# A change to a kernel

A Trainium2 kernel in raw Bass. Each change is traced through the code before it is run; then its result is given, and at the end why.

## The inputs

The reference program's inputs, by name, type and shape:

~~~text
x: float32 [2, 512, 1024]
ctx_4096: float32 [2, 1024, 1024]
g_xattn: float32 [1]
g_ffn: float32 [1]
L0_xattn_x1_scale: float32 [1]
L0_xattn_x1_zp: float32 [1]
L0_xattn_x2_scale: float32 [1]
L0_xattn_x2_zp: float32 [1]
L0_ffn_router_w: float32 [1024, 16]
L0_ffn_router_b: float32 [16]
L0_ffn_router_bias: float32 [16]
L0_ffn_ew1: float32 [16, 1024, 256]
L0_ffn_eb1: float32 [16, 256]
L0_ffn_ew2: float32 [16, 1024, 256]
L0_ffn_eb2: float32 [16, 256]
L0_ffn_ew3: float32 [16, 256, 1024]
L0_ffn_eb3: float32 [16, 1024]
L0_ffn_sw1: float32 [1024, 512]
L0_ffn_sb1: float32 [512]
L0_ffn_sw2: float32 [1024, 512]
L0_ffn_sb2: float32 [512]
L0_ffn_sw3: float32 [512, 1024]
L0_ffn_sb3: float32 [1024]
~~~

## The kernel

This version passes the check below. Parts that the changes do not touch are left out, as marked.

~~~python
import concourse.bass as bass
from concourse import mybir
from contextlib import ExitStack
F32, F16, I32, I16 = mybir.dt.float32, mybir.dt.float16, mybir.dt.int32, mybir.dt.int16
ALU = mybir.AluOpType
ACT = mybir.ActivationFunctionType
AX = mybir.AxisListType.X
P = 128
B, S, D = 2, 512, 1024
KC = D // P
NT = B * S // P
TB = NT // B
E, INTER = 16, 256
GROUPS = 4
SI = 2 * INTER
SC = SI // P
HC = INTER // P
TOPK = 2
SLOTS = TOPK
XLINKS = 3 + NT
QMAX = 255.0
HALF = 128.0
XS = 16.0
WS = 16.0
HS = 0.25
UPS = XS * WS
# ... lines 27 to 29 left out
def build(nc, x, ctx_in, g_xattn, g_ffn, x1_scale, x1_zp, x2_scale, x2_zp, router_w, router_b, router_bias,
# ... lines 31 to 35 left out
    with es:
        def sb(name, shape, dt):
            return es.enter_context(nc.sbuf_tensor(name, shape, dt))
        sems = {}
        def sem(name):
            sems[name] = es.enter_context(nc.semaphore(name))
            return sems[name]
        X = sb("X", [P, NT, D], F32)
# ... lines 44 to 46 left out
        rows = sb("rows", [P, 2, D], F32)
        areaQ = sb("areaQ", [P, 3072], F32)
        wrow = sb("wrow", [P, 2, 2 * D], F16)
        areaW = sb("areaW", [P, 8192], F32)
        SW3 = sb("SW3", [P, 2, SC, D], F16)
# ... lines 52 to 58 left out
        XT = view(areaT, 0, 8192, F16, "p (h k t) -> p h k t", h=2, k=KC)
        Q2 = view(area2, 0, 4096, F16, "p (k n) -> p k n", k=KC)
        Q1T = view(areaQ, 0, 2048, F16, "p (j k t) -> p j k t", j=TB, k=KC)
        QB = view(areaQ, 2048, 1024, F16, "p (a n) -> p a n", a=2)
        CTX0 = view(areaT, 0, 8192, F32, "p (k n) -> p k n", k=KC)
        SW = view(areaW, 0, 8192, F16, "p (h c k n) -> p h c k n", h=2, c=2 * SC, k=KC)
        HT = view(areaH, 0, 2048, F16, "p (h c t) -> p h c t", h=2, c=SC)
        W12F = ring[:, :, :].rearrange("p a n -> p (a n)").rearrange("p (k n) -> p k n", k=KC)
        W3F = [ring[:, 2 * j:2 * j + 2, :] for j in range(SLOTS)]
        W12S = [view(a, 0, 4096, F16, "p (h k n) -> p h k n", h=2, k=KC) for a in (area2, areaW)]
        W3S = [view(areaW, 4096 + 2048 * j, 2048, F16, "p (h c n) -> p h c n", h=2, c=HC) for j in range(SLOTS)]
        W3X = view(areaW, 0, 2048, F16, "p (h c n) -> p h c n", h=2, c=HC)
        HX = view(areaW, 2048, 2048, F16, "p (h c t) -> p h c t", h=2, c=HC)
# ... lines 72 to 81 stand in the diff
        RW = sb("RW", [P, KC, 2, E], F16)
        rb = sb("rb", [P, 2, E], F32)
        sbT = sb("sbT", [P, 2, SC], F32)
        sc6 = sb("sc6", [P, 8], F32)
        sc1 = sb("sc1", [6, 1], F32)
        scx = sb("scx", [6, P], F32)
        cf = sb("cf", [P, 16], F32)
        stats = sb("stats", [P, NT, 12], F32)
        mv = sb("mv", [P, NT, 2], F32)
        lnA = sb("lnA", [P, NT], F32)
        lnB = sb("lnB", [P, NT], F32)
# ... lines 93 to 97 left out
        idh = sb("idh", [P, P], F16)
        onesh = sb("onesh", [P, P], F16)
# ... lines 100 to 108 left out
        PS = es.enter_context(nc.psum_tensor("PS", [P, 8, 512], F32))
        def bank16(b):
            return PS[:, b, :].bitcast(F16).rearrange("p (k t) -> p k t", k=KC)
# ... lines 112 to 127 left out
        seen = small(E // 2, dt=F16)
        m16 = small(E)
        CE, spread = lg, t1
        sA = small(8 + E)
        sB = small(8 + E)
        GR = view(areaQ, 1024, 2048, F32, "p (j b t) -> p j b t", j=SLOTS, b=B)
# ... lines 134 to 139 stand in the diff
        DN_BANK = (6, 0, 2, 4, 6, 0, 2, 4)
        WROW = [wrow[:, i % 2, :] for i in range(NT)]
        for q in range(2):
            WROW[2 + q] = SW3[:, 0, 2 * q:2 * q + 2, :].rearrange("p a n -> p (a n)")
            WROW[TB + 2 + q] = ring[:, q, :].bitcast(F16)
        x_in = [sem(f"x_in{i}") for i in range(NT)]
        ring_in = [sem(f"ring_in{i}") for i in range(4)]
        c0_in = [sem(f"c0_in{i}") for i in range(KC)]
        small_in, bias_in = sem("small_in"), sem("bias_in")
        sc_wide, sc_T, sc_rdy = sem("sc_wide"), sem("sc_T"), sem("sc_rdy")
        consts, ident_rdy, v_chain = sem("consts"), sem("ident_rdy"), sem("v_chain")
# ... lines 151 to 158 stand in the diff
        r1_done = sem("r1_done")
        at_done, at_read = sem("at_done"), sem("at_read")
        ln_xs, ln_hi, ln_lo = sem("ln_xs"), sem("ln_hi"), sem("ln_lo")
        tk_T, tk_hi, tk_lo = sem("tk_T"), sem("tk_hi"), sem("tk_lo")
        rw_hi, rw_lo = sem("rw_hi"), sem("rw_lo")
        su_done, su_silu, su_hf, su_hi, su_lo = sem("su_done"), sem("su_silu"), sem("su_hf"), sem("su_hi"), sem("su_lo")
        sd_done, sd_read = sem("sd_done"), sem("sd_read")
        lg_done, lg_read, lg_sub, lg_exp = sem("lg_done"), sem("lg_read"), sem("lg_sub"), sem("lg_exp")
        m_rdy, cnt_done, el_rdy = sem("m_rdy"), sem("cnt_done"), sem("el_rdy")
        gate_rdy, gate_T, gateT_rdy, gd_out, g_in = sem("gate_rdy"), sem("gate_T"), sem("gateT_rdy"), sem("gd_out"), sem("g_in")
        s3_in, b3_in, eb_in = sem("s3_in"), sem("b3_in"), [sem("eb_in0"), sem("eb_in1")]
        w12_in, w12_hi, w12_lo = [sem(f"w12_in{q}") for q in range(4)], sem("w12_hi"), sem("w12_lo")
        w3_in, w3_hi, w3_lo = [sem("w3_in0"), sem("w3_in1")], sem("w3_hi"), sem("w3_lo")
        eu_done, eu_silu, eu_gated = sem("eu_done"), sem("eu_silu"), sem("eu_gated")
        eu_hf, eu_hi, eu_lo = sem("eu_hf"), sem("eu_hi"), sem("eu_lo")
        dn_done, y_rdy, y_out, rows_fin = sem("dn_done"), sem("y_rdy"), sem("y_out"), sem("rows_fin")
        further, x_chain = sem("further"), sem("x_chain")
        xw_in, xw_hi, xw_lo = [sem(f"xw_in{q}") for q in range(4)], sem("xw_hi"), sem("xw_lo")
        xw3_in, xw3_hi, xw3_lo = sem("xw3_in"), sem("xw3_hi"), sem("xw3_lo")
        xb_in, xg_rdy, xg_T, xgT_rdy = sem("xb_in"), sem("xg_rdy"), sem("xg_T"), sem("xgT_rdy")
        xgd_out, xg_in = sem("xgd_out"), sem("xg_in")
        xu_done, xu_silu, xu_gated = sem("xu_done"), sem("xu_silu"), sem("xu_gated")
        xu_hf, xu_hi, xu_lo = sem("xu_hf"), sem("xu_hi"), sem("xu_lo")
        xd_done, xd_read = sem("xd_done"), sem("xd_read")
        block = es.enter_context(nc.Block())
        CHUNKS = ([("sw", 0, c) for c in range(2 * SC)] + [("ctx", 1, k) for k in range(KC)]
# ... lines 185 to 191 left out
        def consumed(r):
            kind, b, k = CHUNKS[r]
            if kind == "ctx":
                return c_int, b * KC + k + 1
            if kind == "sw":
                return lo_done(k)
            return sw_lo, SW3_LO + k + 1
        def chosen(eng):
            eng.wait_ge(el_rdy, 1)
# ... lines 201 to 210 stand in the diff
                    sp.wait_ge(*consumed(r - 4))
                if kind == "sw":
                    w = sw1 if k % 2 == 0 else sw2
                    sp.dma_start(ring[:, r % 4, :].rearrange("p (k n) -> p k n", k=KC),
                                 w.rearrange("(k p) n -> p k n", p=P)[:, :, (k // 2) * P:(k // 2 + 1) * P])\
                        .then_inc(ring_in[r % 4], 16)
                    return
                rs = slice(k * P, (k + 1) * P)
                src = ctx_in[b, rs, :] if kind == "ctx" else sw3[rs, :]
# ... lines 220 to 227 stand in the diff
            sp.dma_start(rb[:, 1, :], router_bias.partition_broadcast(P)).then_inc(bias_in, 16)
            sp.dma_start(RW32[:, :, :], router_w.rearrange("(k p) e -> p k e", p=P)).then_inc(bias_in, 16)
            def turn_q1(i):
                sp.wait_ge(x_q, i + 1)
                if i == TB:
                    sp.wait_ge(at_done, TB)
                sp.dma_start_transpose(Q1T[:, i % TB, :, :], QB[:, i % 2, :]).then_inc(q1t_in[i % 2], 16)
            def turn_tokens(i):
                sp.wait_ge(ln_hi, i + 1)
                sp.wait_ge(ln_lo, i + 1)
# ... lines 238 to 315 left out
            for i in range(NT):
                if i < NT - 1:
                    sp.wait_ge(y_rdy, 2 * i + 2)
                    sp.dma_start(out_rows[i * P:(i + 1) * P, :], X[:, i, :]).then_inc(y_out, 16)
                    continue
                for h in range(2):
                    hs = slice(h * 512, (h + 1) * 512)
                    sp.wait_ge(y_rdy, 2 * i + h + 1)
                    sp.dma_start(out_rows[i * P:(i + 1) * P, hs], X[:, i, hs]).then_inc(y_out, 16)
            sp.wait_ge(y_out, 16 * (NT + 1))
        @block.gpsimd
        def _(pool):
            nc.gpsimd.memset(idf[:, :], 0.0).then_inc(consts, 1)
            pool.wait_ge(consts, 1)
            nc.gpsimd.affine_select(out=idf[:, :], in_=idf[:, :], compare_op=ALU.not_equal, fill=1.0, base=0,
                                    pattern=[[-1, P]], channel_multiplier=1).then_inc(ident_rdy, 1)
            nc.gpsimd.memset(idh[:, :], 0.0).then_inc(consts, 1)
            nc.gpsimd.memset(mhalf[:, :], -0.5).then_inc(consts, 1)
            nc.gpsimd.memset(onesh[:, :], 1.0).then_inc(consts, 1)
            pool.wait_ge(consts, 4)
            nc.gpsimd.affine_select(out=idh[:, :], in_=idh[:, :], compare_op=ALU.not_equal, fill=1.0, base=0,
                                    pattern=[[-1, P]], channel_multiplier=1).then_inc(ident_rdy, 1)
            nc.gpsimd.iota(iota[:, :], pattern=[[1, 32]], base=0, channel_multiplier=0,
                           allow_small_or_imprecise_dtypes=True).then_inc(consts, 1)
            nc.gpsimd.iota(desc[:, :], pattern=[[-1, E]], base=E, channel_multiplier=0,
                           allow_small_or_imprecise_dtypes=True).then_inc(consts, 1)
            def rstd(lo, n, tiles):
                pool.wait_ge(mv_rdy, tiles)
                nc.gpsimd.tensor_tensor(lnR[:, lo:lo + n], lnV[:, lo:lo + n], mhalf[:, 0:n], ALU.pow)\
# ... lines 345 to 356 stand in the diff
                pool.wait_ge(g_in, 16)
                pool.wait_ge(eu_silu, u + 1)
                nc.gpsimd.tensor_tensor(SA[:, u % 2, :], SA[:, u % 2, :], GR[:, j, b, :], ALU.mult).then_inc(eu_gated, 1)
            for u in range(8):
# ... lines 361 to 371 left out
        def _(act):
            scalars = (x1_scale, x1_zp, x2_scale, x2_zp, g_xattn, g_ffn)
            for n in range(len(scalars)):
                act.dma_start(sc1[n:n + 1, 0:1], scalars[n].rearrange("(a n) -> a n", a=1)).then_inc(small_in, 16)
            act.wait_ge(consts, 4)
            nc.scalar.activation(cf[:, 13:14], mhalf[:, 0:1], ACT.Silu)
# ... lines 378 to 384 stand in the diff
                                     scale=lnA[:, i:i + 1]).then_inc(x_int, 1)
            def quant_ctx(b, k):
                n = b * KC + k
                if b:
                    arrived(act, RING_AT["ctx", b, k])
                    src = ring[:, RING_AT["ctx", b, k] % 4, :]
                else:
                    act.wait_ge(c0_in[k], 16)
                    src = CTX0[:, k, :]
                if n >= 2:
                    act.wait_ge(q2_rdy, n - 1)
                nc.scalar.activation(QI[:, n % 2, :], src, ACT.Relu, bias=cf[:, 12:13],
                                     scale=cf[:, 2:3]).then_inc(c_int, 1)
            def hi_chunk(kind, k):
                r = RING_AT[kind, 0, k]
                arrived(act, r)
                if kind == "sw":
                    dst = SW[:, 0, k, :, :].rearrange("p k n -> p (k n)")
                else:
                    dst = SW3[:, 0, k, :]
# ... lines 405 to 423 stand in the diff
            def tk_lo_evac(i):
                act.wait_ge(tk_T, 2 * i + 2)
                nc.scalar.activation(XT[:, 1, :, i * P:(i + 1) * P], bank16(1), ACT.Copy).then_inc(tk_lo, 1)
            def su_silu_of(u):
# ... lines 428 to 430 left out
                nc.scalar.activation(SA[:, u % 2, :], PS[:, SU_BANK[u], :], ACT.Silu,
                                     bias=sbT[:, 0, u % SC:u % SC + 1], scale=1.0 / UPS).then_inc(su_silu, 1)
            def su_hi_of(u):
                act.wait_ge(su_hf, u + 1)
                if u == SC:
                    act.wait_ge(sd_done, TB)
                nc.scalar.activation(HT[:, 0, u % SC, :], SA[:, u % 2, :], ACT.Copy, scale=HS / UPS).then_inc(su_hi, 1)
            def small_work():
# ... lines 439 to 455 stand in the diff
                ln_rows(i)
                tk_hi_evac(i)
                tk_lo_evac(i)
                if i >= 2:
                    hi_chunk("sw", i + 2)
            for c in range(6, 8):
                hi_chunk("sw", c)
# ... lines 463 to 471 left out
            for k in range(4):
                quant_ctx(1, k)
            su_silu_of(2)
            quant_ctx(1, 4)
            quant_ctx(1, 5)
            su_hi_of(2)
# ... lines 478 to 483 stand in the diff
            su_hi_of(3)
            hi_chunk("sw3", 2)
            hi_chunk("sw3", 3)
# ... lines 487 to 490 left out
            def split_up_quarter(signal, count, got, j, q):
                act.wait_ge(signal, count)
                ks = slice(2 * q, 2 * q + 2)
                nc.scalar.activation(W12S[j][:, 0, ks, :], W12F[:, ks, :], ACT.Copy, scale=WS).then_inc(got, 1)
            def eu_silu_of(u):
# ... lines 496 to 503 left out
                nc.scalar.activation(SA[:, u % 2, :], PS[:, EU_BANK[u], :], ACT.Silu, bias=ebc[:, j, 0, u % 2:u % 2 + 1],
                                     scale=1.0 / UPS).then_inc(eu_silu, 1)
            def eu_hi_of(u):
                j, b, c = u // 4, u // 2 % 2, u % 2
                act.wait_ge(eu_hf, u + 1)
                nc.scalar.activation(HE[b][:, 0, j * HC + c, :], SA[:, u % 2, :], ACT.Copy, scale=HS / UPS)\
# ... lines 510 to 531 left out
            with act.If(n > SLOTS):
                act.wait_ge(eu_done, 8)
                with act.Fori(SLOTS, n) as a:
# ... lines 535 to 540 left out
                    for u in range(4):
                        act.wait_ge(xu_done, 4 * a - 8 + u + 1)
                        nc.scalar.activation(SA[:, u % 2, :], PS[:, 4 + 2 * (u % 2), :], ACT.Silu,
                                             bias=ebc[:, SLOTS, 0, u % 2:u % 2 + 1], scale=1.0 / UPS).then_inc(xu_silu, 1)
                        act.wait_ge(xu_hf, 4 * a - 8 + u + 1)
                        nc.scalar.activation(HX[:, 0, u % 2, u // 2 * S:(u // 2 + 1) * S], SA[:, u % 2, :], ACT.Copy,
                                             scale=HS / UPS).then_inc(xu_hi, 1)
# ... lines 548 to 553 left out
        def _(dve):
            chain = [0]
            def link(ins):
                chain[0] += 1
                ins.then_inc(v_chain, 1)
                dve.wait_ge(v_chain, chain[0])
            v = nc.vector
            norms = [0]
            def bn(i):
                for h in range(2):
                    ins = v.bn_stats(stats[:, i, 6 * h:6 * h + 6], X[:, i, h * 512:(h + 1) * 512])
                link(ins)
                link(v.bn_aggr(mv[:, i, :], stats[:, i, :]))
                v.tensor_scalar(lnV[:, i:i + 1], mv[:, i, 1:2], EPS, None, ALU.add).then_inc(mv_rdy, 1)
            def coefs(lo, n, scale_ap, scale, off_ap):
                sl = slice(lo, lo + n)
                norms[0] += 1
                dve.wait_ge(rstd_rdy, norms[0])
                link(v.tensor_scalar(lnA[:, sl], lnR[:, sl], scale_ap if scale_ap is not None else scale, None, ALU.mult))
                ins = v.scalar_tensor_tensor(lnB[:, sl], mv[:, sl, 0], -1.0, lnA[:, sl], ALU.mult, ALU.mult)
                if off_ap is None:
                    ins.then_inc(coef2, 1)
                    return
                link(ins)
                v.tensor_scalar(lnB[:, sl], lnB[:, sl], off_ap, None, ALU.add).then_inc(coef1, 1)
            def clamp_x(i):
                dve.wait_ge(x_int, i + 1)
                if i >= 2:
                    dve.wait_ge(q1_T, min(i - 1, TB))
                if i >= TB + 2:
                    dve.wait_ge(q1t_in[i % 2], 16)
                v.tensor_scalar(QB[:, i % 2, :], QI[:, 2 + i % 2, :], QMAX, -HALF, ALU.min, ALU.add).then_inc(x_q, 1)
            def evac_q1(i):
                dve.wait_ge(q1_T, i + 1)
                v.tensor_copy(Q1T[:, i, :, :], bank16(2 + i % 2)).then_inc(q1_rdy, 1)
            def clamp_ctx(b, k):
                dve.wait_ge(c_int, b * KC + k + 1)
# ... lines 591 to 597 stand in the diff
                if k == KC - 1:
                    ins.then_inc(s2_rdy, 1)
                else:
                    link(ins)
            def lo_chunk(kind, k):
                r = RING_AT[kind, 0, k]
                dve.wait_ge(sw_hi, (k if kind == "sw" else 2 * SC + k) + 1)
                if kind == "sw":
                    lo, hi = (SW[:, h, k, :, :].rearrange("p k n -> p (k n)") for h in (1, 0))
                else:
                    lo, hi = SW3[:, 1, k, :], SW3[:, 0, k, :]
                v.scalar_tensor_tensor(lo, ring[:, r % 4, :], WS, hi, ALU.mult, ALU.subtract).then_inc(sw_lo, 1)
            def row_terms(b):
                dve.wait_ge(r1_done, b + 1)
                v.tensor_scalar(r1[:, b * TB:(b + 1) * TB], PS[:, 3, 0:TB], cf[:, 7:8], cf[:, 6:7], ALU.mult, ALU.add)\
                    .then_inc(r1_rdy, 1)
            def shared_biases():
# ... lines 615 to 622 stand in the diff
                    .then_inc(at_read, 1)
                dve.wait_ge(at_read, i + 1)
            def ln2_lo(i):
                dve.wait_ge(ln_xs, i + 1)
                dve.wait_ge(ln_hi, i + 1)
                v.tensor_tensor(WROW[i][:, D:2 * D], rows[:, i % 2, :], WROW[i][:, 0:D], ALU.subtract)\
                    .then_inc(ln_lo, 1)
            def su_gate(u):
                dve.wait_ge(su_silu, u + 1)
                v.scalar_tensor_tensor(SA[:, u % 2, :], PS[:, SU_BANK[u] + 1, :], sbT[:, 1, u % SC:u % SC + 1],
                                       SA[:, u % 2, :], ALU.add, ALU.mult).then_inc(su_hf, 1)
            def su_low(u):
                dve.wait_ge(su_hi, u + 1)
                v.scalar_tensor_tensor(HT[:, 1, u % SC, :], SA[:, u % 2, :], HS / UPS, HT[:, 0, u % SC, :], ALU.mult,
                                       ALU.subtract).then_inc(su_lo, 1)
# ... lines 638 to 640 left out
            def sd_evac(i):
                dve.wait_ge(sd_done, i + 1)
                pb = SD_BANK[i]
                Xi = X[:, i, :].rearrange("p (h n) -> p h n", h=2)
                v.scalar_tensor_tensor(Xi, PS[:, pb:pb + 2, :], cf[:, 11:12], Xi, ALU.mult, ALU.add)\
# ... lines 646 to 721 left out
            def low_down(j):
                for q in range(HC):
                    dve.wait_ge(w3_hi, HC * j + q + 1)
                    v.scalar_tensor_tensor(W3S[j][:, 1, q, :], W3F[j][:, q, :], WS, W3S[j][:, 0, q, :], ALU.mult,
                                           ALU.subtract).then_inc(w3_lo, 1)
            def eu_gate(u):
                j = u // 4
                dve.wait_ge(eu_gated, u + 1)
                v.scalar_tensor_tensor(SA[:, u % 2, :], PS[:, EU_BANK[u] + 1, :], ebu[:, j, u % 2:u % 2 + 1],
                                       SA[:, u % 2, :], ALU.add, ALU.mult).then_inc(eu_hf, 1)
            def eu_low(u):
                j, b, c = u // 4, u // 2 % 2, u % 2
                dve.wait_ge(eu_hi, u + 1)
                v.scalar_tensor_tensor(HE[b][:, 1, j * HC + c, :], SA[:, u % 2, :], HS / UPS, HE[b][:, 0, j * HC + c, :],
                                       ALU.mult, ALU.subtract).then_inc(eu_lo, 1)
            def shared_row():
                dve.wait_ge(s3_in, 16)
                link(v.tensor_scalar(S3, S3, cf[:, 1:2], None, ALU.mult))
            def finish_rows(i):
                dve.wait_ge(ln_hi, i + 1)
                dve.wait_ge(b3_in, 32)
                link(v.scalar_tensor_tensor(X[:, i, :], X[:, i, :], r1[:, i:i + 1], S3, ALU.add, ALU.add))
                link(v.scalar_tensor_tensor(X[:, i, :], B3[0], tgate[:, 0, i:i + 1], X[:, i, :], ALU.mult, ALU.add))
                v.scalar_tensor_tensor(X[:, i, :], B3[1], tgate[:, 1, i:i + 1], X[:, i, :], ALU.mult, ALU.add)\
                    .then_inc(rows_fin, 1)
            def tile_out(i):
                pb = DN_BANK[i]
                for h in range(2):
                    hs = slice(h * 512, (h + 1) * 512)
                    dve.wait_ge(dn_done, 2 * i + h + 1)
                    v.scalar_tensor_tensor(X[:, i, hs], PS[:, pb + h, :], cf[:, 11:12], X[:, i, hs], ALU.mult, ALU.add)\
                        .then_inc(y_rdy, 1)
            dve.wait_ge(x_in[0], 16)
            bn(0)
            dve.wait_ge(small_in, 96)
            v.tensor_copy(scx[:, :], sc1[:, 0:1].to_broadcast([6, P])).then_inc(sc_wide, 1)
# ... lines 758 to 825 stand in the diff
            coefs(TB, 2, cf[:, 3:4], None, sc6[:, 1:2])
            for i in range(TB + 2, NT):
                dve.wait_ge(x_in[i], 16)
                bn(i)
            su_gate(0)
            lo_chunk("sw", 6)
            coefs(TB + 2, 2, cf[:, 3:4], None, sc6[:, 1:2])
            lo_chunk("sw", 7)
            clamp_x(TB)
            clamp_x(TB + 1)
# ... lines 836 to 838 left out
            clamp_ctx(1, 0)
            clamp_x(TB + 2)
            clamp_ctx(1, 1)
            clamp_x(TB + 3)
            for k in range(2, 4):
                clamp_ctx(1, k)
            su_gate(2)
            for k in range(4, 6):
                clamp_ctx(1, k)
            su_low(2)
            for k in range(6, KC):
                clamp_ctx(1, k)
# ... lines 851 to 892 left out
            with dve.If(n > SLOTS):
                with dve.Fori(SLOTS, n) as a:
# ... lines 895 to 906 left out
                    for u in range(4):
                        dve.wait_ge(xu_gated, 4 * a - 8 + u + 1)
                        v.scalar_tensor_tensor(SA[:, u % 2, :], PS[:, 5 + 2 * (u % 2), :], ebu[:, SLOTS, u % 2:u % 2 + 1],
                                               SA[:, u % 2, :], ALU.add, ALU.mult).then_inc(xu_hf, 1)
                        dve.wait_ge(xu_hi, 4 * a - 8 + u + 1)
                        ts = slice(u // 2 * S, (u // 2 + 1) * S)
                        v.scalar_tensor_tensor(HX[:, 1, u % 2, ts], SA[:, u % 2, :], HS / UPS, HX[:, 0, u % 2, ts], ALU.mult,
                                               ALU.subtract).then_inc(xu_lo, 1)
                    for q in range(HC):
                        dve.wait_ge(xw3_hi, 2 * a - 4 + q + 1)
                        v.scalar_tensor_tensor(W3X[:, 1, q, :], W3F[0][:, q, :], WS, W3X[:, 0, q, :], ALU.mult,
                                               ALU.subtract).then_inc(xw3_lo, 1)
                    for i in range(NT):
                        Xi = X[:, i, :].rearrange("p (h n) -> p h n", h=2)
                        dve.wait_ge(xd_done, 8 * a - 16 + i + 1)
                        linked(v.scalar_tensor_tensor(Xi, PS[:, 2 * (i % 2):2 * (i % 2) + 2, :], cf[:, 11:12], Xi, ALU.mult,
                                                      ALU.add))
                        v.scalar_tensor_tensor(X[:, i, :], B3[1], tgate[:, SLOTS, i:i + 1], X[:, i, :], ALU.mult, ALU.add)\
# ... lines 925 to 930 left out
        def _(pe):
            mm = nc.tensor.matmul
            pe.wait_ge(ident_rdy, 1)
            pe.wait_ge(sc_wide, 1)
            nc.tensor.transpose(PS[:, 3, 16:22], scx[:, :], idf[0:6, 0:6]).then_inc(sc_T, 1)
            pe.wait_ge(ident_rdy, 2)
            def transpose_q1(i):
                pe.wait_ge(x_q, i + 1)
                if i >= 2:
                    pe.wait_ge(q1_rdy, i - 1)
                if i == 1:
                    pe.wait_ge(sc_rdy, 1)
                for k in range(KC):
                    last = nc.tensor.transpose(bank16(2 + i % 2)[:, k, :], QB[:, i % 2, k * P:(k + 1) * P], idh[:, :])
# ... lines 945 to 958 stand in the diff
                else:
                    for j in range(2):
                        pe.wait_ge(q1t_in[j], 32)
                    pe.wait_ge(at_read, TB)
                for j in range(TB):
                    for k in range(KC):
                        last = mm(PS[:, 3, j:j + 1], Q1T[:, j, k, :], onesh[:, 0:1], start=(k == 0), stop=(k == KC - 1))
                last.then_inc(r1_done, 1)
            def bias_columns():
                pe.wait_ge(sbr_in, 32)
                nc.tensor.transpose(PS[:, 3, 8:16], sbr[:, :], idf[0:8, 0:8]).then_inc(sb_T, 1)
            def transpose_tokens(i):
# ... lines 971 to 975 left out
                for k in range(KC):
                    last = nc.tensor.transpose(bank16(0)[:, k, :], WROW[i][:, k * P:(k + 1) * P], idh[:, :])
                last.then_inc(tk_T, 1)
                pe.wait_ge(ln_lo, i + 1)
                if i:
                    pe.wait_ge(tk_lo, i)
                for k in range(KC):
                    last = nc.tensor.transpose(bank16(1)[:, k, :], WROW[i][:, D + k * P:D + (k + 1) * P], idh[:, :])
                last.then_inc(tk_T, 1)
            def shared_up(half, c, w, lo=0, hi=S):
                tk = slice(half * S + lo, half * S + hi)
                if half == 0 or c == 3:
                    pe.wait_ge(su_hf, half * SC + (c - 1 if half == 0 else 1))
                if half == 0:
                    pe.wait_ge(*lo_done(2 * c + w))
                for k in range(KC):
                    for n, (wp, xp) in enumerate(((0, 0), (0, 1), (1, 0))):
                        last = mm(PS[:, SU_BANK[half * SC + c] + w, lo:hi], SW[:, wp, 2 * c + w, k, :],
# ... lines 994 to 996 left out
            def first_blocks(i):
# ... lines 998 to 1010 left out
                for c in range(2):
                    for w in range(2):
                        pe.wait_ge(*lo_done(2 * c + w))
                        for k in range(KC):
                            last = mm(PS[:, 4 + 2 * c + w, tk], SW[:, 1, 2 * c + w, k, :], XT[:, 0, k, tk], start=False,
                                      stop=(k == KC - 1))
                    if i == TB - 1:
                        last.then_inc(su_done, 1)
            def shared_down(tile):
                pb, i = SD_BANK[tile], tile % TB
                for h in range(2):
                    hs = slice(h * 512, (h + 1) * 512)
                    for c in range(SC):
                        for n, (hp, wp) in enumerate(((0, 0), (1, 0), (0, 1))):
                            last = mm(PS[:, pb + h, :], HT[:, hp, c, i * P:(i + 1) * P], SW3[:, wp, c, hs],
                                      start=(c == 0 and n == 0), stop=(c == SC - 1 and n == 2))
                last.then_inc(sd_done, 1)
            def router(i):
                o = PS[:, 7, i * 2 * E:(i + 1) * 2 * E]
                for k in range(KC):
                    mm(o, XT[:, 0, k, i * P:(i + 1) * P], RW[:, k, :, :].rearrange("p h e -> p (h e)"),
                       start=(k == 0), stop=False)
                    last = mm(o[:, 0:E], XT[:, 1, k, i * P:(i + 1) * P], RW[:, k, 0, :], start=False,
# ... lines 1034 to 1075 stand in the diff
                first_blocks(i)
            for c in range(2, SC):
                for w in range(2):
# ... lines 1079 to 1096 stand in the diff
                pe.wait_ge(at_read, TB + (1, 2, 3, 1)[i])
                if i == 3:
                    pe.wait_ge(sd_read, 1)
# ... lines 1100 to 1113 left out
            mm(PS[:, 1, 0:E], onesh[:, :], seen, start=True, stop=True).then_inc(cnt_done, 1)
# ... lines 1115 to 1117 left out
            nc.tensor.transpose(PS[0:SLOTS * NT, 1, P:2 * P], gate[:, 0:SLOTS, :].rearrange("p j t -> p (j t)"), idf[:, :])\
# ... lines 1119 to 1122 left out
            def expert_up(u):
                j, b, c = u // 4, u // 2 % 2, u % 2
                if u == 0:
                    pe.wait_ge(su_hf, SC + 3)
                elif u == 1:
                    pe.wait_ge(gateT_rdy, 1)
                elif u == 2:
                    pe.wait_ge(su_hf, SC + 2)
# ... lines 1131 to 1134 left out
                for w in range(2):
                    cs = slice(w * INTER + c * P, w * INTER + (c + 1) * P)
                    for k in range(KC):
                        if k % 2 == 0 and u % 4 == 0 and w == 0:
                            pe.wait_ge(w12_lo, 4 * j + k // 2 + 1)
                        for n, (wp, xp) in enumerate(((0, 0), (0, 1), (1, 0))):
                            last = mm(PS[:, EU_BANK[u] + w, :], W12S[j][:, wp, k, cs], XT[:, xp, k, b * S:(b + 1) * S],
# ... lines 1142 to 1146 left out
            with pe.If(n > SLOTS):
                pe.wait_ge(eu_hf, 8)
                with pe.Fori(SLOTS, n) as a:
# ... lines 1150 to 1152 left out
                    for u in range(4):
                        if u >= 2:
                            pe.wait_ge(xu_hf, 4 * a - 8 + u - 1)
                        for w in range(2):
                            cs = slice(w * INTER + u % 2 * P, w * INTER + (u % 2 + 1) * P)
                            for k in range(KC):
                                for m, (wp, xp) in enumerate(((0, 0), (0, 1), (1, 0))):
                                    last = mm(PS[:, 4 + 2 * (u % 2) + w, :], W12S[0][:, wp, k, cs],
# ... lines 1161 to 1166 left out
                    for i in range(NT):
                        if i >= 2:
                            pe.wait_ge(xd_read, 8 * a - 16 + i - 1)
                        for h in range(2):
                            for c in range(HC):
                                for m, (hp, wp) in enumerate(((0, 0), (1, 0), (0, 1))):
                                    last = mm(PS[:, 2 * (i % 2) + h, :], HX[:, hp, c, i * P:(i + 1) * P],
# ... lines 1174 to 1177 left out
            def tile_down(i):
# ... lines 1179 to 1186 left out
                for h in range(2):
# ... lines 1188 to 1191 left out
                    for s, (ht, q, w3, c) in enumerate(parts):
                        for m, (hp, wp) in enumerate(((0, 0), (1, 0), (0, 1))):
                            last = mm(PS[:, DN_BANK[i] + h, :], ht[:, hp, q, ts], w3[:, wp, c, hs],
# ... lines 1195 to 1221 left out
~~~

## The check

Each version is built for the chip and then run in the instruction-level simulator with its race detector on. The run must end, and the outputs must be finite and agree with the reference within bounds. A version can fail by a data race, a semaphore race, a deadlock, NaN or inf, wrong values, a read of memory that it has not written, or a refusal by the build. The simulator fills memory that was never written with NaN and refuses most reads of bytes that still belong to an earlier tile.

## Change 1, to the kernel above

~~~diff
--- before.py
+++ after.py
@@ -72,10 +72,10 @@
         S3 = wrow[:, 0, :].bitcast(F32)
         QI = sb("QI", [P, 4, D], I16)
         S2 = sb("S2", [P, D], F16)
-        C1 = sb("C1", [P, 2, P], F16)
         sbr = sb("sbr", [8, P], F32)
         B3b = sb("B3b", [P, D], F32)
         B3 = [wrow[:, 1, :].bitcast(F32), B3b[:, :]]
+        CROW = B3b
         ebc = sb("ebc", [P, SLOTS + 1, 2, HC], F32)
         ebu = sb("ebu", [P, SLOTS + 1, HC], F32)
         RW32 = sb("RW32", [P, KC, E], F32)
@@ -134,6 +134,7 @@
         HE = [a[:, :, :].rearrange("p a n -> p (a n)").bitcast(F16).rearrange("p (h q t) -> p h q t", h=2, q=2 * HC)
               for a in (rows, QI)]
         AT_BANK = (0, 4, 6, 2, 0, 2, 4, 6)
+        CROW_BANK = (6, 4)
         SD_BANK = (0, 2, 4, 0)
         SU_BANK = (4, 6, 4, 6, 4, 2, 6, 4)
         EU_BANK = (6, 0, 2, 4, 6, 0, 2, 4)
@@ -151,8 +152,9 @@
         coef1, tanh_rdy, mv_rdy, rstd_rdy = sem("coef1"), sem("tanh_rdy"), sem("mv_rdy"), sem("rstd_rdy")
         var_eps = sem("var_eps")
         x_int, x_q, q1_T, q1_rdy = sem("x_int"), sem("x_q"), sem("q1_T"), sem("q1_rdy")
-        c_int, q2_rdy, s2_rdy, c1_rdy = sem("c_int"), sem("q2_rdy"), sem("s2_rdy"), sem("c1_rdy")
-        r1_rdy, x_r1, coef2 = sem("r1_rdy"), sem("x_r1"), sem("coef2")
+        c_int, q2_rdy, s2_rdy, crow_done = sem("c_int"), sem("q2_rdy"), sem("s2_rdy"), sem("crow_done")
+        r1_rdy, coef2, row_coef = sem("r1_rdy"), sem("coef2"), sem("row_coef")
+        crow_rdy, x0_row, x_row = sem("crow_rdy"), sem("x0_row"), sem("x_row")
         q1t_in, xt_in = [sem("q1t_in0"), sem("q1t_in1")], [sem(f"xt_in{i}") for i in range(TB)]
         sw_hi, sw_lo = sem("sw_hi"), sem("sw_lo")
         sbr_in, sb_T, sbT_rdy = sem("sbr_in"), sem("sb_T"), sem("sbT_rdy")
@@ -201,10 +203,22 @@
             return eng.value_load(nexp[0:1, 0:1], min_val=TOPK, max_val=E)
         @block.sync
         def _(sp):
-            for i in range(TB):
+            def load_tile(i):
                 sp.dma_start(X[:, i, :], x_t[i]).then_inc(x_in[i], 16)
-            for k in range(KC):
+            def load_ctx0(k):
                 sp.dma_start(CTX0[:, k, :], ctx_in[0, k * P:(k + 1) * P, :]).then_inc(c0_in[k], 16)
+            load_tile(0)
+            load_ctx0(0)
+            load_tile(1)
+            for k in range(1, 5):
+                load_ctx0(k)
+            load_tile(2)
+            load_ctx0(5)
+            load_ctx0(6)
+            load_tile(3)
+            load_ctx0(7)
+            sp.dma_start(sbr[0:SC, :], sb1.rearrange("(c p) -> c p", p=P)).then_inc(sbr_in, 16)
+            sp.dma_start(sbr[SC:2 * SC, :], sb2.rearrange("(c p) -> c p", p=P)).then_inc(sbr_in, 16)
             def load_chunk(r):
                 kind, b, k = CHUNKS[r]
                 if r >= 4:
@@ -220,8 +234,6 @@
                 sp.dma_start(ring[:, r % 4, :], src).then_inc(ring_in[r % 4], 16)
             for r in range(4):
                 load_chunk(r)
-            sp.dma_start(sbr[0:SC, :], sb1.rearrange("(c p) -> c p", p=P)).then_inc(sbr_in, 16)
-            sp.dma_start(sbr[SC:2 * SC, :], sb2.rearrange("(c p) -> c p", p=P)).then_inc(sbr_in, 16)
             for i in range(TB, NT):
                 sp.dma_start(X[:, i, :], x_t[i]).then_inc(x_in[i], 16)
             sp.dma_start(rb[:, 0, :], router_b.partition_broadcast(P)).then_inc(bias_in, 16)
@@ -345,12 +357,29 @@
                     .then_inc(rstd_rdy, 1)
             rstd(0, 1, 1)
             rstd(1, 1, 2)
-            rstd(2, 2, TB)
-            for i in range(TB):
+            def add_column_row(i):
+                pool.wait_ge(crow_rdy, i // TB + 1)
+                nc.gpsimd.tensor_tensor(X[:, i, :], X[:, i, :], CROW[:, :], ALU.add).then_inc(x_row, 1)
+            rstd(2, 1, 3)
+            rstd(3, 1, TB)
+            pool.wait_ge(x_int, TB)
+            add_column_row(1)
+            rstd(0, 1, TB + 1)
+            add_column_row(2)
+            rstd(1, 1, TB + 2)
+            add_column_row(3)
+            for i in range(2, TB):
                 rstd(i, 1, TB + i + 1)
             rstd(TB, 2, 2 * TB + 2)
             rstd(TB + 2, 2, 3 * TB)
-            for i in range(TB, NT):
+            pool.wait_ge(x_int, NT)
+            add_column_row(TB)
+            add_column_row(TB + 1)
+            rstd(TB, 1, 3 * TB + 1)
+            add_column_row(TB + 2)
+            rstd(TB + 1, 1, 3 * TB + 2)
+            add_column_row(TB + 3)
+            for i in range(TB + 2, NT):
                 rstd(i, 1, 2 * TB + i + 1)
             def gate_unit(u):
                 j, b = u // 4, u // 2 % 2
@@ -378,7 +407,7 @@
             act.wait_ge(sc_rdy, 1)
             nc.scalar.activation(cf[:, 0:2], sc6[:, 4:6], ACT.Tanh).then_inc(tanh_rdy, 1)
             def quant_x(i):
-                act.wait_ge(coef1, (1, 2, 3, 3, 4, 4, 5, 5)[i])
+                act.wait_ge(coef1, (1, 2, 3, 4, 5, 5, 6, 6)[i])
                 if i >= 2:
                     act.wait_ge(x_q, i - 1)
                 nc.scalar.activation(QI[:, 2 + i % 2, :], X[:, i, :], ACT.Relu, bias=lnB[:, i:i + 1],
@@ -405,19 +434,26 @@
                 nc.scalar.activation(dst, ring[:, r % 4, :], ACT.Copy, scale=WS).then_inc(sw_hi, 1)
             def ln_rows(i):
                 act.wait_ge(coef2, i + 1)
-                if i >= 2:
-                    act.wait_ge(ln_lo, i - 1)
-                nc.scalar.activation(rows[:, i % 2, :], X[:, i, :], ACT.Identity, bias=lnB[:, i:i + 1],
-                                     scale=lnA[:, i:i + 1]).then_inc(ln_xs, 1)
                 if i in (TB, TB + 1):
                     act.wait_ge(tk_T, 2 * TB)
                 if i >= TB + 2:
                     act.wait_ge(sw_lo, SW3_LO + SC)
                 nc.scalar.activation(WROW[i][:, 0:D], X[:, i, :], ACT.Identity, bias=lnB[:, i:i + 1],
                                      scale=lnA[:, i:i + 1]).then_inc(ln_hi, 1)
-            def evac_q1(i):
-                act.wait_ge(q1_T, i + 1)
-                nc.scalar.activation(Q1T[:, i, :, :], bank16(2 + i % 2), ACT.Copy).then_inc(q1_rdy, 1)
+                if i >= 2:
+                    act.wait_ge(ln_lo, i - 1)
+                nc.scalar.activation(rows[:, i % 2, :], X[:, i, :], ACT.Identity, bias=lnB[:, i:i + 1],
+                                     scale=lnA[:, i:i + 1]).then_inc(ln_xs, 1)
+            def column_row(b):
+                pb = CROW_BANK[b]
+                act.wait_ge(crow_done, b + 1)
+                act.wait_ge(row_coef, 1)
+                if b == 0:
+                    act.wait_ge(x0_row, 1)
+                else:
+                    act.wait_ge(x_row, TB - 1)
+                nc.scalar.activation(CROW[:, :].rearrange("p (h n) -> p h n", h=2), PS[:, pb:pb + 2, :], ACT.Copy,
+                                     scale=cf[:, 10:11]).then_inc(crow_rdy, 1)
             def tk_hi_evac(i):
                 act.wait_ge(tk_T, 2 * i + 1)
                 nc.scalar.activation(XT[:, 0, :, i * P:(i + 1) * P], bank16(0), ACT.Copy).then_inc(tk_hi, 1)
@@ -439,17 +475,17 @@
                 act.wait_ge(bias_in, 16 * 3)
                 nc.scalar.activation(RW[:, :, 0, :], RW32[:, :, :], ACT.Copy, scale=WS).then_inc(rw_hi, 1)
             act.wait_ge(tanh_rdy, 2)
+            quant_ctx(0, 0)
             quant_x(0)
-            quant_ctx(0, 0)
+            quant_ctx(0, 1)
             quant_x(1)
-            evac_q1(0)
-            quant_ctx(0, 1)
-            evac_q1(1)
+            for k in range(2, 6):
+                quant_ctx(0, k)
             quant_x(2)
-            quant_ctx(0, 2)
+            quant_ctx(0, 6)
+            quant_ctx(0, 7)
             quant_x(3)
-            for k in range(3, KC):
-                quant_ctx(0, k)
+            column_row(0)
             for c in range(4):
                 hi_chunk("sw", c)
             for i in range(TB):
@@ -478,6 +514,7 @@
             quant_ctx(1, 6)
             quant_ctx(1, 7)
             act.wait_ge(tk_T, 2 * TB)
+            column_row(1)
             su_silu_of(3)
             hi_chunk("sw3", 0)
             hi_chunk("sw3", 1)
@@ -591,7 +628,9 @@
                 if b and k == 0:
                     dve.wait_ge(at_done, TB)
                 v.tensor_scalar(Q2[:, k, :], QI[:, k % 2, :], QMAX, -HALF, ALU.min, ALU.add).then_inc(q2_rdy, 1)
-                dve.wait_ge(q2_rdy, b * KC + k + 1)
+                if b == 0:
+                    return
+                dve.wait_ge(q2_rdy, KC + k + 1)
                 if k == 0:
                     return
                 ins = v.tensor_tensor(S2[:, :], Q2[:, 0, :] if k == 1 else S2[:, :], Q2[:, k, :], ALU.add)
@@ -615,8 +654,18 @@
                 dve.wait_ge(sb_T, 1)
                 v.tensor_copy(sbT[:, 0, :], PS[:, 3, 8:8 + SC]).then_inc(sbT_rdy, 1)
                 v.tensor_scalar(sbT[:, 1, :], PS[:, 3, 8 + SC:8 + 2 * SC], UPS, None, ALU.mult).then_inc(sbT_rdy, 1)
+            def first_tile_row():
+                pb = CROW_BANK[0]
+                dve.wait_ge(crow_done, 1)
+                dve.wait_ge(x_int, 1)
+                X0 = X[:, 0, :].rearrange("p (h n) -> p h n", h=2)
+                v.scalar_tensor_tensor(X0, PS[:, pb:pb + 2, :], cf[:, 10:11], X0, ALU.mult, ALU.add).then_inc(x0_row, 1)
             def attend(i):
                 dve.wait_ge(at_done, i + 1)
+                if i == 0:
+                    dve.wait_ge(x0_row, 1)
+                else:
+                    dve.wait_ge(x_row, i)
                 pb = AT_BANK[i]
                 v.scalar_tensor_tensor(X[:, i, :].rearrange("p (h n) -> p h n", h=2), PS[:, pb:pb + 2, :], cf[:, 4:5],
                                        X[:, i, :].rearrange("p (h n) -> p h n", h=2), ALU.mult, ALU.add)\
@@ -758,68 +807,70 @@
             dve.wait_ge(sc_T, 1)
             v.tensor_copy(sc6[:, 0:6], PS[:, 3, 16:22]).then_inc(sc_rdy, 1)
             dve.wait_ge(sc_rdy, 1)
+            link(v.reciprocal(cf[:, 2:3], sc6[:, 2:3]))
+            v.tensor_copy(cf[:, 12:13], sc6[:, 3:4]).then_inc(tanh_rdy, 1)
             link(v.reciprocal(cf[:, 3:4], sc6[:, 0:1]))
             coefs(0, 1, cf[:, 3:4], None, sc6[:, 1:2])
-            link(v.reciprocal(cf[:, 2:3], sc6[:, 2:3]))
-            v.tensor_copy(cf[:, 12:13], sc6[:, 3:4]).then_inc(tanh_rdy, 1)
             dve.wait_ge(x_in[1], 16)
             bn(1)
+            clamp_ctx(0, 0)
             clamp_x(0)
             coefs(1, 1, cf[:, 3:4], None, sc6[:, 1:2])
+            evac_q1(0)
+            clamp_ctx(0, 1)
+            clamp_x(1)
+            link(v.tensor_scalar(cf[:, 8:9], sc6[:, 1:2], -1.0, HALF, ALU.mult, ALU.add))
+            clamp_ctx(0, 2)
+            evac_q1(1)
             dve.wait_ge(x_in[2], 16)
             bn(2)
-            clamp_ctx(0, 0)
-            clamp_x(1)
+            clamp_ctx(0, 3)
+            clamp_ctx(0, 4)
+            coefs(2, 1, cf[:, 3:4], None, sc6[:, 1:2])
+            dve.wait_ge(tanh_rdy, 2)
+            link(v.tensor_scalar(cf[:, 4:5], cf[:, 0:1], sc6[:, 0:1], sc6[:, 2:3], ALU.mult, ALU.mult))
+            v.tensor_scalar(cf[:, 10:11], cf[:, 4:5], cf[:, 8:9], None, ALU.mult).then_inc(row_coef, 1)
+            dve.wait_ge(row_coef, 1)
+            clamp_ctx(0, 5)
             dve.wait_ge(x_in[3], 16)
             bn(3)
-            clamp_ctx(0, 1)
-            coefs(2, 2, cf[:, 3:4], None, sc6[:, 1:2])
-            link(v.tensor_scalar(cf[:, 8:9], sc6[:, 1:2], -1.0, HALF, ALU.mult, ALU.add))
-            dve.wait_ge(consts, 6)
-            link(v.tensor_scalar(C1[:, 0, :], onesh[:, :], cf[:, 8:9], None, ALU.mult))
-            v.scalar_tensor_tensor(C1[:, 1, :], onesh[:, :], cf[:, 8:9], C1[:, 0, :], ALU.mult, ALU.subtract)\
-                .then_inc(c1_rdy, 1)
             clamp_x(2)
-            clamp_ctx(0, 2)
+            clamp_ctx(0, 6)
+            coefs(3, 1, cf[:, 3:4], None, sc6[:, 1:2])
             evac_q1(2)
+            clamp_ctx(0, 7)
             clamp_x(3)
-            clamp_ctx(0, 3)
+            first_tile_row()
             evac_q1(3)
-            clamp_ctx(0, 4)
-            clamp_ctx(0, 5)
-            dve.wait_ge(tanh_rdy, 2)
-            link(v.tensor_scalar(cf[:, 4:5], cf[:, 0:1], sc6[:, 0:1], sc6[:, 2:3], ALU.mult, ALU.mult))
-            clamp_ctx(0, 6)
+            attend(0)
+            bn(0)
             link(v.tensor_scalar(cf[:, 9:10], sc6[:, 3:4], -1.0, HALF, ALU.mult, ALU.add))
             link(v.tensor_scalar(cf[:, 7:8], cf[:, 4:5], cf[:, 9:10], None, ALU.mult))
             link(v.tensor_scalar(cf[:, 6:7], cf[:, 7:8], cf[:, 8:9], float(D), ALU.mult, ALU.mult))
             row_terms(0)
             shared_biases()
-            clamp_ctx(0, 7)
-            attend(0)
-            bn(0)
+            coefs(0, 1, None, XS, None)
             attend(1)
-            coefs(0, 1, None, XS, None)
-            bn(1)
             lo_chunk("sw", 0)
             ln2_lo(0)
+            bn(1)
+            lo_chunk("sw", 1)
+            lo_chunk("sw", 2)
             coefs(1, 1, None, XS, None)
+            lo_chunk("sw", 3)
             attend(2)
-            lo_chunk("sw", 1)
             bn(2)
             ln2_lo(1)
-            lo_chunk("sw", 2)
             coefs(2, 1, None, XS, None)
-            lo_chunk("sw", 3)
             attend(3)
+            bn(3)
             ln2_lo(2)
-            bn(3)
             link(v.tensor_scalar(cf[:, 11:12], cf[:, 1:2], 1.0 / DNS, None, ALU.mult))
             coefs(3, 1, None, XS, None)
+            lo_chunk("sw", 4)
+            ln2_lo(3)
             dve.wait_ge(x_in[TB], 16)
             bn(TB)
-            ln2_lo(3)
-            lo_chunk("sw", 4)
             dve.wait_ge(x_in[TB + 1], 16)
             bn(TB + 1)
             lo_chunk("sw", 5)
@@ -945,14 +996,20 @@
                 last.then_inc(q1_T, 1)
             def products(i, k):
                 for h in range(2):
-                    mm(PS[:, AT_BANK[i] + h, :], Q1T[:, i % TB, k, :], Q2[:, k, h * 512:(h + 1) * 512],
-                       start=(k == 0), stop=False)
-            def column_sums(i):
+                    last = mm(PS[:, AT_BANK[i] + h, :], Q1T[:, i % TB, k, :], Q2[:, k, h * 512:(h + 1) * 512],
+                              start=(k == 0), stop=(k == KC - 1))
+                if k == KC - 1:
+                    last.then_inc(at_done, 1)
+            def column_sums(k):
                 for h in range(2):
-                    for n in range(2):
-                        last = mm(PS[:, AT_BANK[i] + h, :], C1[:, n, :], S2[:, h * 512:(h + 1) * 512], start=False,
-                                  stop=(n == 1))
-                last.then_inc(at_done, 1)
+                    last = mm(PS[:, CROW_BANK[0] + h, :], onesh[:, :], Q2[:, k, h * 512:(h + 1) * 512],
+                              start=(k == 0), stop=(k == KC - 1))
+                if k == KC - 1:
+                    last.then_inc(crow_done, 1)
+            def column_row():
+                for h in range(2):
+                    last = mm(PS[:, CROW_BANK[1] + h, :], onesh[:, :], S2[:, h * 512:(h + 1) * 512], start=True, stop=True)
+                last.then_inc(crow_done, 1)
             def row_sums(b):
                 if b == 0:
                     pe.wait_ge(q1_rdy, TB)
@@ -1034,42 +1091,49 @@
                               stop=(k == KC - 1))
                 if i == NT - 1:
                     last.then_inc(lg_done, 1)
+            pe.wait_ge(consts, 4)
             transpose_q1(0)
+            pe.wait_ge(q2_rdy, 1)
+            column_sums(0)
+            pe.wait_ge(q1_rdy, 1)
+            products(0, 0)
+            pe.wait_ge(q2_rdy, 2)
+            column_sums(1)
+            products(0, 1)
             transpose_q1(1)
-            pe.wait_ge(q1_rdy, 1)
-            for k in range(2):
+            pe.wait_ge(q2_rdy, 3)
+            column_sums(2)
+            products(0, 2)
+            pe.wait_ge(q1_rdy, 2)
+            for k in range(3):
+                products(1, k)
+            for k in range(3, 6):
                 pe.wait_ge(q2_rdy, k + 1)
+                column_sums(k)
                 products(0, k)
-            pe.wait_ge(q1_rdy, 2)
-            for k in range(2):
                 products(1, k)
             transpose_q1(2)
-            pe.wait_ge(q2_rdy, 3)
-            products(0, 2)
-            products(1, 2)
+            for k in range(6, KC):
+                pe.wait_ge(q2_rdy, k + 1)
+                column_sums(k)
+                products(0, k)
+                products(1, k)
             transpose_q1(3)
             pe.wait_ge(q1_rdy, 3)
-            for k in range(3):
+            pe.wait_ge(crow_rdy, 1)
+            for k in range(4):
                 products(2, k)
-            for k in range(3, KC):
-                pe.wait_ge(q2_rdy, k + 1)
-                for i in range(TB - 1):
-                    products(i, k)
-                if k == 4:
-                    pe.wait_ge(q1_rdy, TB)
-                    bias_columns()
-                if k == 5:
-                    row_sums(0)
-            pe.wait_ge(c1_rdy, 1)
-            pe.wait_ge(s2_rdy, 1)
-            for i in range(TB - 1):
-                column_sums(i)
+            row_sums(0)
+            bias_columns()
+            for k in range(4, KC):
+                products(2, k)
             pe.wait_ge(r1_rdy, 1)
             pe.wait_ge(sbT_rdy, 2)
-            for k in range(KC):
+            for k in range(4):
                 products(TB - 1, k)
-            column_sums(TB - 1)
             transpose_tokens(0)
+            for k in range(4, KC):
+                products(TB - 1, k)
             for i in range(TB):
                 pe.wait_ge(tk_hi, i + 1)
                 pe.wait_ge(tk_lo, i + 1)
@@ -1079,18 +1143,21 @@
                     shared_up(0, c, w)
             row_sums(1)
             pe.wait_ge(q2_rdy, 2 * KC)
-            pe.wait_ge(s2_rdy, 2)
+            pe.wait_ge(s2_rdy, 1)
+            pe.wait_ge(su_hf, 3)
+            column_row()
             for i in range(TB, NT):
                 if i == TB:
                     pe.wait_ge(tk_hi, TB)
                     pe.wait_ge(tk_lo, TB)
                 if i == TB + 1:
                     pe.wait_ge(r1_rdy, B)
-                if i >= TB + 2:
-                    pe.wait_ge(su_hf, i - TB + 1)
+                if i == TB + 2:
+                    pe.wait_ge(crow_rdy, 2)
+                if i == TB + 3:
+                    pe.wait_ge(su_hf, SC)
                 for k in range(KC):
                     products(i, k)
-                column_sums(i)
             pe.wait_ge(su_lo, SC)
             pe.wait_ge(sw_lo, SW3_LO + SC)
             for i in range(TB):
~~~

### Trace

1. The diff in order.
 - C1 goes; CROW aliases B3b. CROW_BANK=(6,4).
 - Semaphores c1_rdy and x_r1 go; crow_done, row_coef, crow_rdy, x0_row and x_row come.
 - Sync: X and CTX0 loads interleave; the sbr loads move earlier.
 - Pool: rstd(2,2) splits in two; add_column_row(i) updates X[1..7].
 - ACT: quant_x thresholds; ln_rows writes WROW before rows; evac_q1 leaves; column_row(b) reads two banks into CROW; the first-half order changes.
 - DVE: S2 only for b=1; first_tile_row; attend waits x0_row/x_row; new order; `dve.wait_ge(consts, 6)` goes.
 - PE: column_sums(k) into banks 6/7, column_row into 4/5, at_done inside products, row_sums(0) now before bias_columns.

2. Arithmetic. Formerly cf8·sum entered PSUM and was scaled by cf4. Now cf10 = cf4·cf8 scales the column sum before it is added to X. That is the same term. S2 holds integers up to 8·128 = 1024 in size, exact in fp16.

3. Sync loads. Each X tile and CTX0 block keeps its own semaphore, and every consumer waits on that one or on work that comes behind such a wait. The reordering exposes no reader.

4. Norm counts. mv_rdy on DVE runs 1..4 for the first norms, 5..8 for the second norms of tiles 0..3, 9..12 for tiles 4..7, then 13..16. Pool waits 1,2,3,4,5,6,7,8,10,12,13,14,15,16, which agrees. coef1 increments for tiles 0,1,2,3, pair 4-5 and pair 6-7 give (1,2,3,4,5,5,6,6).

5. Could Pool change X before its quantisation read? It waits `x_int, TB` before tile 1 and `x_int, NT` before tile 4. first_tile_row waits x_int 1. x_row is 1,2,3 for tiles 1..3 and 4..7 for tiles 4..7, so `dve.wait_ge(x_row, i)` names the right add for each tile. Scalar cf10 is complete through `row_coef`.

6. CROW reuse. column_row(1) waits x_row 3, so adds 1..3 have read the first row. B3b is later the B3[1] bias row, and its DMA stands in left-out lines. As a row of a chosen expert it would follow el_rdy, hence routing, hence attend(7), which waits x_row 7. No printed line contradicts this.

7. Banks of the first column row. column_sums(0..7) form one group in 6/7 with start at k=0. DVE reads them after crow_done 1 and signals x0_row; ACT reads after x0_row and signals crow_rdy. products(2,0) in bank 6 waits crow_rdy 1. All three accesses are ordered.

8. Second column row, banks 4/5. SU_BANK[2]=4 is released by `pe.wait_ge(su_hf, 3)`. Tile 6 (bank 4) waits crow_rdy 2; tile 7 (bank 6) waits su_hf 4, the release of unit 3; tile 4 waits tk_hi/tk_lo; tile 5 waits r1_rdy 2. s2_rdy now has one increment, and its wait is 1.

9. Deadlock, first half. PE transpose_q1(0) needs x_q 1, from clamp_x(0). products(0,1) needs q2_rdy 2, which DVE gives before evac_q1(1), and transpose_q1(1) follows. Middle: transpose_q1(2) needs q2_rdy 6 and x_q 3; clamp_ctx(0,5) and clamp_x(2) precede evac_q1(2). Last: column_sums(7) needs clamp_ctx(0,7), before first_tile_row; transpose_q1(3) needs x_q 4, also earlier. ACT issues quant_ctx(0,6) and (0,7) before quant_x(3), matching DVE. No cycle.

10. Deadlock, later. ln2_lo(0) needs ACT ln_rows(0), which follows hi_chunk 0..3; their four ring loads have no predecessor. ACT then waits tk_T; transpose_tokens(0) follows products(3,0..3), which need r1_rdy 1 and sbT_rdy 2, produced before coefs(0). lo_chunk 4 precedes ln2_lo(3), and hi_chunk 4 precedes ln_rows(3). ACT column_row(1) needs q2_rdy 16, and all quant_ctx calls are issued before it. Pool add 3 needs bn(1)'s second run, which precedes attend(3). The second-half attends are in left-out lines.

11. ln_rows swap. ln_hi no longer proves that the later read of X[i] into rows has ended, and finish_rows waits only `ln_hi, i + 1`. Does anything else cover it? ln2_lo waits ln_xs, and tgate needs every token's low half routed, so ln_lo 8 comes first. WROW[4] is rewritten after tk_T 8, which implies ln_lo 4. Safe.

12. Removed wait consts 6: iota and desc are issued on Pool before rstd. Each Q7 core finishes its share of one instruction before starting the next, so rstd's completion on all cores implies theirs, and DVE waits rstd_rdy.

13. Bank 3. Before, the order was bias_columns then row_sums(0), so r1_done implied that the transpose into bank 3 had also finished, matmuls completing in order. Now PE runs `row_sums(0)` then `bias_columns()`. row_sums writes PS[:,3,0:4] and raises r1_done to 1. bias_columns waits only `sbr_in, 32`, met early by the moved loads, and transposes into PS[:,3,8:16].

14. DVE row_terms(0) waits only `r1_done, 1` and reads PS[:,3,0:TB]. Is the transpose ordered before or after that read? sb_T is awaited only afterwards, in shared_biases. PE does not await r1_rdy until after bias_columns. Neither direction has an edge. The byte ranges differ, but the Trainium skill's PSUM page says a TensorE write and a VectorE read in the same bank and quadrant collide even at disjoint columns, and asks for guarding by bank.

15. How near in time? Both row_sums and the DVE tail follow evac_q1(3). DVE then runs attend(0), bn(0) and three links before row_terms, while PE runs 32 one-column matmuls and one transpose. The transpose probably ends first, so a detector looking only at real overlap or exact bytes may stay silent.

16. Other bank 3 uses: transpose_q1(3) is evacuated before row_sums (`q1_rdy, TB`), and products(3) waits r1_rdy 1 and sbT_rdy 2. Ordered.

17. Weighing: counts, values and slots close. The one open place is bank 3, the DVE read in row_terms(0) against the PE transpose in bias_columns, with no ordering edge. The forecast is a PSUM bank race, with real doubt over whether the check sees disjoint columns.

Verdict before the run: it fails with a data race (chance of passing: 42 in 100).

### Result

The version failed with a data race.

~~~text
PsumBankConflict: PSUM bank conflict (core 0): DVE READ(PS) and the earlier PE WRITE(PS) both use PSUM bank 3, partitions 0-31, and nothing orders them: the earlier instruction is PE instruction #122 and engine DVE is only synchronized with PE instructions through #121.
Prior Instruction I-1835 :  PE Matmult wait:S[sbr_in]>=32 out=[dt.float32@PS_set+1544:[[4096, 128], [1, 8]]] in=[dt.float32@idf_set:[[128, 8], [1, 8]], dt.float32@sbr_set:[[128, 8], [1, 128]]] start_tensor_calc=True stop_tensor_calc=True is_transpose=True tile_size=(32, 128) tile_position=(0, 0)  update:S[sb_T]++1
Current Instruction I-965 : DVE TensorScalarPtr wait:S[r1_done]>=1 out=[dt.float32@r1_set:[[8, 128], [1, 4]]] in=[dt.float32@PS_set+1536:[[4096, 128], [1, 4]], dt.float32@cf_set+7:[[16, 128], [1, 1]], dt.float32@cf_set+6:[[16, 128], [1, 1]]] op0=AluOpType.mult reverse0=False op1=AluOpType.add reverse1=False apply_transpose=False is_tensor_scalar_addr=False is_scalar_tensor_tensor=False is_tensor_tensor_scan=False negate_second_output=False  update:S[r1_rdy]++1
~~~

## Trying a fix

Steps 13 and 14 found it: PE #122, I-1835, is the transpose of `bias_columns()`; I-965 is `row_terms(0)`, whose `r1_done` covers PE only through #121. The transpose must precede `row_sums(0)`, yet follow `evac_q1(3)` of bank 3, hence `q1_rdy, TB` first.

~~~diff
--- before.py
+++ after.py
@@ -1124,6 +1124,7 @@
             for k in range(4):
                 products(2, k)
+            pe.wait_ge(q1_rdy, TB)
+            bias_columns()
             row_sums(0)
-            bias_columns()
             for k in range(4, KC):
                 products(2, k)
~~~

`r1_done` now follows the transpose in PE order, so `row_terms(0)` and then `shared_biases` read bank 3 after both PE writes. The wait keeps the transpose behind `evac_q1(3)`; `row_sums(0)` already needed that count, so no new cycle arises. `start` in `row_sums` clears bits, not the bias data. What remains is a second fault, perhaps in left-out lines, that this stop hid. Chance of passing: 84 in 100.

The patched version passed the check.

The run passed, so it confirms that the transpose is ordered before `row_terms(0)` in the simulator; the patched version was not run on a chip. The patch cures the fault and keeps the rest of the change. It gives up one freedom: `row_sums(0)`, and with it `r1_done`, now also stands behind `sbr_in` 32. The added wait was not tested apart from the swap. The sentence that the transpose "must precede `row_sums(0)`" was too strong: with the order of the change kept, a wait for `sb_T` 1 before the read in `row_terms(0)` would also order the two; that version was not run.

## Why change 1 failed

The rule that decides the case is that two engines on one bank and quadrant need ordering even at disjoint columns; the Trainium skill's PSUM page states it. Before the change PE ran the transpose at `k == 4`, behind `q1_rdy, TB`, and the row sums at `k == 5`, so one signal covered both. On a chip an overlap in time would raise `PSUM_COLLISION` and could corrupt the read.

The trace in hindsight. The forecast was right, and by the real cause: the deciding steps 13 and 14 hold. Step 15 left open whether a detector "may stay silent"; the message settles that, since it objects to missing order on the bank although the columns are disjoint. Step 6 (where B3b is loaded), step 10 (later attends) and step 11 (routing before `finish_rows`) rested partly on left-out lines. The patched version keeps those parts of the change, so its pass supports them in the simulator only. Step 11 is wrong that `finish_rows` waits only `ln_hi, i + 1`: it also waits `b3_in, 32`; its argument does not need that wait.

To carry over. When an engine's instructions on one PSUM bank and quadrant change order, recheck what each other engine that reads or writes there waits on: a signal from one instruction does not cover a later one, so some other wait must order that one, even when the columns are disjoint.
